# Half-width unit steps: input rows turned through the DRAM bounce and the VectorE transpose instead of TensorE, and the high half of the mid activations cast on ScalarE

A Trainium2 kernel in raw Bass, reviewed for correctness before it was run.

## The reference

~~~python
import numpy as np
import jax
import jax.numpy as jnp
def _softmax(x, axis=-1):
    return jax.nn.softmax(x, axis=axis)
def _gelu(x):
    return jax.nn.gelu(x, approximate=True)
def _silu(x):
    return jax.nn.silu(x)
def _sigmoid(x):
    return jax.nn.sigmoid(x)
def _layernorm(x, axis=-1, eps=1e-05):
    m = jnp.mean(x, axis=axis, keepdims=True)
    v = jnp.var(x, axis=axis, keepdims=True)
    return (x - m) / jnp.sqrt(v + eps)
def _scatter_add(tgt, idx, src, axis=0):
    return tgt.at[idx].add(src)
def _segment_sum(src, seg, n):
    return jax.ops.segment_sum(src, seg, n)
kernel_name = 'mk_adaln_ffn_d1_seqx_r4_ca6032'
def setup_inputs(seed: int=0):
    np.random.seed(seed)
    _w = jnp.asarray
    def _rec_inputs():
        import jax
        import jax.numpy as jnp
        _rk = jax.random.key(seed)
        x = -0.0003929 + 0.9999 * jax.random.normal(jax.random.fold_in(_rk, 1), (8, 512, 256), jnp.float32)
        _lenS = 512 - jax.random.randint(jax.random.fold_in(_rk, 7), (8,), 0, max(1, 512 // 4) + 1, jnp.int32)
        _lenS2 = 512 - jax.random.randint(jax.random.fold_in(_rk, 8), (8,), 0, max(1, 512 // 4) + 1, jnp.int32)
        cond_256 = -0.0209273 + 1.04763 * jax.random.normal(jax.random.fold_in(_rk, 11), (8, 64), jnp.float32)
        return (x, cond_256)
    x, cond_256 = _rec_inputs()
    def _L0_cond_setup():
        import jax, jax.numpy as jnp
        import numpy as np
        EPS = 1e-08
        def hamilton(q1, q2):
            w1, x1, y1, z1 = (q1[..., i, :] for i in range(4))
            w2, x2, y2, z2 = (q2[..., i, :] for i in range(4))
            w = w1 * w2 - x1 * x2 - y1 * y2 - z1 * z2
            x = w1 * x2 + x1 * w2 + y1 * z2 - z1 * y2
            y = w1 * y2 - x1 * z2 + y1 * w2 + z1 * x2
            z = w1 * z2 + x1 * y2 - y1 * x2 + z1 * w2
            return jnp.stack([w, x, y, z], axis=-2)
        def _normalize(q):
            return q / jnp.sqrt(jnp.sum(q * q, axis=0, keepdims=True) + EPS)
        key = jax.random.key(seed)
        k1, k2, k3, k4 = jax.random.split(key, 4)
        B, T, d_model = (4, 1024, 256)
        quat_dim = d_model // 4
        x = jax.random.normal(k1, (B, T, d_model), dtype=jnp.float32)
        q_left = jax.random.normal(k2, (4, quat_dim), dtype=jnp.float32)
        q_right = jax.random.normal(k3, (4, quat_dim), dtype=jnp.float32)
        spectral_gate = jax.random.uniform(k4, (1, 1, 1, quat_dim), dtype=jnp.float32)
        return {'x': x, 'q_left': q_left, 'q_right': q_right, 'spectral_gate': spectral_gate}
    _L0_cond_all = _L0_cond_setup()
    _L0_cond_in = {k: v for k, v in _L0_cond_all.items() if k in ('q_right', 'spectral_gate')}
    del _L0_cond_all
    def _L0_ffn_setup():
        import jax, jax.numpy as jnp
        import numpy as np
        D_IN, D_H, D_OUT = (256, 256, 256)
        D_MOE = 1024
        N_EXPERTS = 8
        TOP_K = 2
        key = jax.random.key(seed)
        ks = jax.random.split(key, 10)
        s = lambda d: 1.0 / np.sqrt(d)
        x = jax.random.normal(ks[0], (2, 512, D_IN), dtype=jnp.float32)
        W_in = jax.random.normal(ks[1], (D_IN, D_H), dtype=jnp.float32) * s(D_IN)
        b_in = jnp.zeros((D_H,), jnp.float32)
        W_gate = jax.random.normal(ks[2], (D_H, N_EXPERTS), dtype=jnp.float32) * s(D_H)
        b_gate = jnp.zeros((N_EXPERTS,), jnp.float32)
        W1 = jax.random.normal(ks[3], (N_EXPERTS, D_H, D_MOE), dtype=jnp.float32) * s(D_H)
        b1 = jnp.zeros((N_EXPERTS, D_MOE), jnp.float32)
        W2 = jax.random.normal(ks[4], (N_EXPERTS, D_MOE, D_H), dtype=jnp.float32) * s(D_MOE)
        b2 = jnp.zeros((N_EXPERTS, D_H), jnp.float32)
        W_out = jax.random.normal(ks[5], (D_H, D_OUT), dtype=jnp.float32) * s(D_H)
        b_out = jnp.zeros((D_OUT,), jnp.float32)
        return {'x': x, 'W_in': W_in, 'b_in': b_in, 'W_gate': W_gate, 'b_gate': b_gate, 'W1': W1, 'b1': b1, 'W2': W2, 'b2': b2, 'W_out': W_out, 'b_out': b_out}
    _L0_ffn_all = _L0_ffn_setup()
    _L0_ffn_in = {k: v for k, v in _L0_ffn_all.items() if k in ('W_in', 'b_in', 'W_gate', 'b_gate', 'W1', 'b1', 'W2', 'b2', 'W_out', 'b_out')}
    del _L0_ffn_all
    return {'x': x, 'cond_256': cond_256, 'L0_cond_q_right': _L0_cond_in['q_right'], 'L0_cond_spectral_gate': _L0_cond_in['spectral_gate'], 'L0_ffn_W_in': _L0_ffn_in['W_in'], 'L0_ffn_b_in': _L0_ffn_in['b_in'], 'L0_ffn_W_gate': _L0_ffn_in['W_gate'], 'L0_ffn_b_gate': _L0_ffn_in['b_gate'], 'L0_ffn_W1': _L0_ffn_in['W1'], 'L0_ffn_b1': _L0_ffn_in['b1'], 'L0_ffn_W2': _L0_ffn_in['W2'], 'L0_ffn_b2': _L0_ffn_in['b2'], 'L0_ffn_W_out': _L0_ffn_in['W_out'], 'L0_ffn_b_out': _L0_ffn_in['b_out']}
def reference(x, cond_256, L0_cond_q_right, L0_cond_spectral_gate, L0_ffn_W_in, L0_ffn_b_in, L0_ffn_W_gate, L0_ffn_b_gate, L0_ffn_W1, L0_ffn_b1, L0_ffn_W2, L0_ffn_b2, L0_ffn_W_out, L0_ffn_b_out):
    import jax
    import jax.numpy as jnp
    def _L0_cond_ref(x, q_left, q_right, spectral_gate):
        import jax, jax.numpy as jnp
        import numpy as np
        EPS = 1e-08
        def hamilton(q1, q2):
            w1, x1, y1, z1 = (q1[..., i, :] for i in range(4))
            w2, x2, y2, z2 = (q2[..., i, :] for i in range(4))
            w = w1 * w2 - x1 * x2 - y1 * y2 - z1 * z2
            x = w1 * x2 + x1 * w2 + y1 * z2 - z1 * y2
            y = w1 * y2 - x1 * z2 + y1 * w2 + z1 * x2
            z = w1 * z2 + x1 * y2 - y1 * x2 + z1 * w2
            return jnp.stack([w, x, y, z], axis=-2)
        def _normalize(q):
            return q / jnp.sqrt(jnp.sum(q * q, axis=0, keepdims=True) + EPS)
        B, T, d_model = x.shape
        quat_dim = d_model // 4
        x_quat = x.reshape(B, T, 4, quat_dim)
        x_spectral = jnp.fft.fft(x_quat, axis=1)
        x_filtered = jnp.fft.ifft(x_spectral * spectral_gate, axis=1).real.astype(x.dtype)
        q_left_n = _normalize(q_left)
        q_right_n = _normalize(q_right)
        conj_sign = jnp.array([1.0, -1.0, -1.0, -1.0], dtype=x.dtype)[:, None]
        q_right_conj = q_right_n * conj_sign
        x_right = hamilton(x_filtered, q_right_conj)
        x_rotated = hamilton(q_left_n, x_right)
        return x_rotated.reshape(B, T, d_model)
    def _L0_ffn_ref(x, W_in, b_in, W_gate, b_gate, W1, b1, W2, b2, W_out, b_out):
        import jax, jax.numpy as jnp
        import numpy as np
        D_IN, D_H, D_OUT = (256, 256, 256)
        D_MOE = 1024
        N_EXPERTS = 8
        TOP_K = 2
        B, S, _ = x.shape
        h = x @ W_in + b_in
        t = h.reshape(B * S, -1)
        logits = t @ W_gate + b_gate
        probs = jax.nn.softmax(logits, axis=-1)
        topv, topi = jax.lax.top_k(probs, TOP_K)
        topv = topv / jnp.sum(topv, axis=-1, keepdims=True)
        route = jnp.zeros_like(probs).at[jnp.arange(t.shape[0])[:, None], topi].set(topv)
        mid = jax.nn.relu(jnp.einsum('nd,edh->neh', t, W1) + b1)
        eout = jnp.einsum('neh,ehd->ned', mid, W2) + b2
        moe_out = jnp.einsum('ne,ned->nd', route, eout)
        out = moe_out.reshape(B, S, -1) @ W_out + b_out
        return out
    x = x + _L0_ffn_ref(_L0_cond_ref(x, cond_256, L0_cond_q_right, L0_cond_spectral_gate), L0_ffn_W_in, L0_ffn_b_in, L0_ffn_W_gate, L0_ffn_b_gate, L0_ffn_W1, L0_ffn_b1, L0_ffn_W2, L0_ffn_b2, L0_ffn_W_out, L0_ffn_b_out)
    return x
_drawn_inputs = setup_inputs
def setup_inputs(seed=0):
    import zlib
    import numpy as np
    out = dict(_drawn_inputs(seed))
    spreads = {'L0_ffn_b_in': (0.0, 0.1),
     'L0_ffn_b_gate': (0.0, 0.1),
     'L0_ffn_b1': (0.0, 0.1),
     'L0_ffn_b2': (0.0, 0.1),
     'L0_ffn_b_out': (0.0, 0.1)}
    factors = {}
    for name, (base, spread) in spreads.items():
        noise = np.random.default_rng([zlib.crc32(name.encode()), seed]).standard_normal(out[name].shape)
        drawn = base * np.exp(spread * noise) if base else spread * noise
        out[name] = jnp.asarray(drawn.astype(out[name].dtype))
    for name, factor in factors.items():
        out[name] = (out[name] * factor).astype(out[name].dtype)
    return out
~~~

## The kernel before

This version passed the check below.

Parts that the change does not touch are left out, as marked.

~~~python
import concourse.bass as bass
from concourse import mybir
from contextlib import ExitStack
def moe_program(nc, x, cond, q_right, gate, W_in, b_in, W_gate, b_gate, W1, b1, W2, b2, W_out, b_out, out):
    f32, f16, bf16, i32 = mybir.dt.float32, mybir.dt.float16, mybir.dt.bfloat16, mybir.dt.int32
    ALU, ACT, AX = mybir.AluOpType, mybir.ActivationFunctionType, mybir.AxisListType
    P = 128
    N, D = x.shape
    E, _, F = W1.shape
    KD, KF = D // P, F // P
    NT = N // P
    K = 2
    TS = 256
    H = TS // P
    NBIG = -((E * (TS - 1) - K * N) // TS)
    NUNIT = (K * N + E * (P - 1)) // P - NBIG * H
    NSTEP = NBIG + NUNIT
    NTILE = NBIG + (NUNIT + H - 1) // H
    NA = NBIG * H + NUNIT
    BROWS = NBIG * TS
    CH = D // 4
    NCOND = cond.shape[0]
    XG = 4
    NG = NT // XG
    NP = NT // 2
    LG = 2
    LQ4 = 4
    LT = NT // LG
    zbuf = nc.dram_tensor("z_by_token", (N, 2 * D), f16, kind="Internal").ap()
    rowbuf = nc.dram_tensor("rows_by_slot", (2 * TS, 2 * D), f16, kind="Internal").ap()
    ybuf = nc.dram_tensor("y_by_choice", (K * N + NA * P, D), f32, kind="Internal").ap()
    ctx = ExitStack()
    with ctx:
        def sb(name, shape, dt):
            return ctx.enter_context(nc.sbuf_tensor(name, shape, dt))
        def sem(name):
            return ctx.enter_context(nc.semaphore(name))
        bank = [ctx.enter_context(nc.psum_tensor(f"bank{i}", [P, 512], f32)) for i in range(8)]
        FB = [bank[i] for i in (0, 1, 6, 7)]
        XB = [bank[i] for i in (2, 3)]
        YB = [bank[i] for i in (4, 5)]
        LB = [bank[i] for i in (6, 7)]
        ENDB = [bank[i] for i in (3, 4)]
        TB = [bank[i] for i in (2, 3)]
        ZB = [bank[i] for i in (0, 1, 4, 6, 5)]
        NZ = len(ZB)
# ... lines 47 to 103 left out
        TE = NT * E
# ... lines 105 to 149 left out
        RAW = KD * F
# ... lines 151 to 158 left out
        MU = (2 * KF + 2 * KD) * TS
        midu = region[:, MU:MU + KF * TS].bitcast(f16).rearrange("p (s l b c) -> p s l b c", s=2, l=2, b=4)
        RG = (3 * KF + 2 * KD) * TS
# ... lines 162 to 164 left out
        RR = RG + 4 * H * D
# ... lines 166 to 171 left out
        CT = 2
        NS = NT // CT
        SF = CT * K * D
# ... lines 175 to 183 left out
        XC = NT // 4
# ... lines 185 to 241 left out
        s_g = [sem(f"rows_gathered{i}") for i in range(2)]
        s_bw = [sem(f"rows_bounced_out{i}") for i in range(2)]
        s_br = [sem(f"rows_bounced_in{i}") for i in range(2)]
        s_xv = sem("rows_turned")
        s_xp, s_xc = sem("rows_transposed"), sem("turned_rows_copied")
        s_f = [sem(f"first_rows_gathered{i}") for i in range(H)]
        s_r0p = sem("first_rows_transposed")
        s_r0h, s_r0l = sem("first_rows_high"), sem("first_rows_low")
        s_mp = sem("mid_product")
        s_mf = sem("mid_relu")
        s_mh, s_mq = sem("mid_high"), sem("mid_split")
        s_yp, s_ys = sem("y_product"), sem("y_ready")
        s_sc = [sem(f"rows_scattered{i}") for i in range(2)]
# ... lines 255 to 266 left out
        TH = NT // 2
        x_h, out_h, z_h = (a.rearrange("(h p t) d -> h p t d", h=2, p=P) for a in (x, out, zbuf))
        y_h = ybuf[0:K * N, :].rearrange("(h p t k) d -> h p t k d", h=2, p=P, k=K)
        def tokens(a, t, n):
            return a[t // TH][:, t % TH:t % TH + n]
        def quarter(j, i):
            if i < 2:
                return raw1[:, i, :], w1s[:, j, 0, i, :], w1s[:, j, 1, i, :], s12[:, j, 0:1].bitcast(f32)
            k = slice((i - 2) * KF // 2, (i - 1) * KF // 2)
            return tuple(a.rearrange("p k d -> p (k d)") for a in (raw2[:, k], w2s[:, j, 0, k], w2s[:, j, 1, k])
                         ) + (s12[:, j, 1:2].bitcast(f32),)
        def later(i, n):
            return not isinstance(i, int) or i >= n
        GT = (NBIG - 1) // E
        def rank_of(a):
            return max(a - 1, 0) // GT
        def phase(a):
            return a - 1 if a <= GT else (a - 1) % GT
        def first_step(a):
            return a if a < NBIG else NBIG + (a - NBIG) * H
        def halves(a):
            return H if a < NTILE - 1 else NA - (NTILE - 1) * H
        def last_step(a):
            return first_step(a) + (0 if a < NBIG else halves(a) - 1)
        def place(v):
            return (v, None) if v < NBIG else (NBIG + (v - NBIG) // H, (v - NBIG) % H)
        def rows_done(a):
            return 16 * (H * ((a + 1) // 2 - 1) + halves(a))
        def turned(v):
            return 1 if v == 1 else v - NBIG + 2
        def cols(v):
            return TS if v < NBIG else P
        def mid_at(v, l, b):
            return mids[:, v % 2, l, b, :] if v < NBIG else midu[:, v % 2, l, b, :]
        def tiles(eng, step):
            for a in range(GT + 1):
                step(a, a % 2, 0, a - 1, (a + 2) // 2)
            with eng.Fori(0, (E - 2) // 2) as g:
                for t in range(2 * GT):
                    step(g * (2 * GT) + (GT + 1 + t), (GT + 1 + t) % 2, g * 2 + (1 + t // GT), t % GT,
                         g * GT + (GT + 3 + t) // 2)
            for a in range((E - 1) * GT + 1, NBIG):
                step(a, a % 2, E - 1, a - (E - 1) * GT - 1, (a + 2) // 2)
        def combine(step):
            for i in range(NS):
                step(i, i % 2)
        def load_channels(eng, half):
            rows = slice(half * CH, (half + 1) * CH)
            with nc.allow_non_contiguous_dma(reason="a few hundred words, one per channel"):
                eng.dma_start(qsrc[rows, 4:4 + NCOND], cond.rearrange("c q -> q c")).then_inc(s_q, 16)
                eng.dma_start(qsrc[rows, 0:4], q_right.rearrange("c q -> q c")).then_inc(s_q, 16)
        def load_gate(eng, half):
            rows = slice(half * CH, (half + 1) * CH)
            with nc.allow_non_contiguous_dma(reason="one word per channel"):
                eng.dma_start(qsrc[rows, 4 + NCOND:5 + NCOND], gate.rearrange("c q -> q c")).then_inc(s_gt, 16)
        @block.sync
        def _(sp):
# ... lines 324 to 333 left out
                sp.dma_start(raw1[:], W1[bass.ds(e, 1)].rearrange("e (p k) f -> p (e k) f", p=P)).then_inc(s_w1, 16)
            def load_w2(j):
                e = sp.value_load(order_i[0:1, j:j + 1], min_val=0, max_val=E - 1)
                if j:
                    sp.wait_ge(s_wl, 4 * j)
                sp.dma_start(raw2[:], W2[bass.ds(e, 1)].rearrange("e (k p) f -> p (e k) f", p=P)).then_inc(s_w2, 16)
                sp.dma_start(b2b[:, j, :], b2[bass.ds(e, 1), :].rearrange("e d -> (e d)").partition_broadcast(P)
                             ).then_inc(s_w2, 16)
            def bounce(a):
                sp.wait_ge(s_g[a % 2], rows_done(a))
                if a >= 4:
                    sp.wait_ge(s_br[a % 2], 64 * (a // 2 - 1))
                rows = rowbuf[a % 2 * TS:(a % 2 + 1) * TS, :]
                sp.dma_start(rows.rearrange("(h p) d -> p h d", h=H), gx[:, a % 2]).then_inc(s_bw[a % 2], 16)
                sp.wait_ge(s_bw[a % 2], 16 * (a // 2))
                if a >= 4:
                    sp.wait_ge(s_xv, a - 3)
                for q in range(4):
                    sp.dma_start(gq[32 * q:32 * (q + 1), a % 2],
                                 rows.rearrange("(j i) (q c) -> q i j c", j=4 * H, q=4)[q]).then_inc(s_br[a % 2], 16)
            def load_residual(q):
                if q == 0:
                    sp.wait_ge(s_yp, NBIG)
                if q == 2:
                    sp.wait_ge(s_yp, NBIG + H)
                if q == NS // 2 - 2:
                    sp.wait_ge(s_mp, 4 * (NSTEP - 1))
                for i in range(2 * q, 2 * q + 2):
                    sp.dma_start(residual(i), tokens(x_h, i * CT, CT)).then_inc(s_xf[q], 16)
            def store_z(i):
                sp.wait_ge(s_zlo, i + 1)
                sp.dma_start(tokens(z_h, 2 * i, 2), zst[:, i].rearrange("p (t c) l k -> p t (c l k)", t=2)
                             ).then_inc(s_zst, 16)
            for i in range(2):
                store_z(i)
            sp.wait_ge(s_ord, 1)
            load_w1(0)
            load_w2(0)
            for i in range(2, NP):
                store_z(i)
            sp.wait_ge(s_f[H - 1], 16)
            load_w1(1)
            load_w2(1)
            for a in range(NTILE):
                if a + 2 < NBIG:
                    bounce(a + 2)
                if NBIG + 1 <= a < NBIG + NS // 2 - 1:
                    load_residual(a - NBIG - 1)
            for q in range(NS // 2 - 2, NS // 2):
                load_residual(q)
            for p in range(2):
                sp.wait_ge(s_sc[p], sum(16 * halves(a) for a in range(p, NTILE, 2)))
            for i in range(2):
                sp.dma_start(pairs(i)[:, 0:1], tokens(y_h, i * CT, 1)).then_inc(s_y0[i], 16)
            for i in range(2, NS):
                sp.dma_start(pairs(i), tokens(y_h, i * CT, CT)).then_inc(s_yi[i], 16)
            sp.wait_ge(s_o, NS - 1)
# ... lines 391 to 398 left out
        def _(pool):
            chain = [0]
            def link(ins):
                chain[0] += 1
                ins.then_inc(s_pc, 1)
                pool.wait_ge(s_pc, chain[0])
            g = nc.gpsimd
            link(g.memset(ident[:], 0.0))
            g.affine_select(out=ident[:], in_=ident[:], compare_op=ALU.not_equal, fill=1.0, base=0,
                            pattern=[[-1, P]], channel_multiplier=1).then_inc(s_id, 1)
            pool.wait_ge(s_id, 1)
            link(g.memset(mask[:], 0.0))
            link(g.affine_select(out=mask[:], in_=mask[:], compare_op=ALU.not_equal, fill=1.0, base=0,
# ... lines 412 to 415 left out
            link(g.affine_select(out=before[:], in_=before[:], compare_op=ALU.is_ge, fill=0.0, base=0,
                                 pattern=[[-1, P]], channel_multiplier=1))
            g.tensor_copy(ident16[:], ident[:])
            g.memset(ones[:], 1.0)
            g.memset(ones16[:], 1.0)
# ... lines 421 to 423 left out
            g.iota(iota_e[:], [[1, E]], base=-E, channel_multiplier=0, allow_small_or_imprecise_dtypes=True)
            g.iota(first_row[:, 0:NBIG], [[TS, NBIG]], base=0, channel_multiplier=0,
                   allow_small_or_imprecise_dtypes=True)
            g.iota(first_row[:, NBIG:NSTEP], [[P, NUNIT]], base=0, channel_multiplier=0,
                   allow_small_or_imprecise_dtypes=True)
            g.iota(t16[:], [[0, 2], [1, NT // 2]], base=1, channel_multiplier=NT // 2, allow_small_or_imprecise_dtypes=True)
# ... lines 430 to 435 left out
            g.memset(scan_keep[:, :, 0:1], 0.0).then_inc(s_const, 1)
            pool.wait_ge(s_b3f, 16)
            for q in range(3):
                link(g.tensor_copy(b3r[:, q, :], b3f[:, q, :]))
# ... lines 440 to 447 left out
            def table(j):
                e = pool.value_load(order_i[0:1, j:j + 1], min_val=0, max_val=E - 1)
                pool.wait_ge(s_s, j + 1)
                hx = hf[:, 0:1]
                u, low, k2, k3, k4, k5 = (kk[:, i, j:j + 1] for i in range(6))
# ... lines 453 to 465 left out
            def gather(a):
                for h in range(halves(a)):
                    at = src[:, 1, a * H + h:a * H + h + 1]
                    g.indirect_dma_start(out=gx[:, a % 2, h, :], out_offset=None, in_=zbuf,
                                         in_offset=bass.IndirectOffsetOnAxis(ap=at, axis=0)
                                         ).then_inc(s_g[a % 2] if a else s_f[h], 16)
            def scatter(a):
                for h in range(halves(a)):
                    pool.wait_ge(s_ys, first_step(a) + 1 + (h if a >= NBIG else 0))
                    at = dst[:, a * H + h:a * H + h + 1]
                    g.indirect_dma_start(out=ybuf, out_offset=bass.IndirectOffsetOnAxis(ap=at, axis=0),
                                         in_=ysb[:, a % 2, h, :], in_offset=None).then_inc(s_sc[a % 2], 16)
            pool.wait_ge(s_idx, 1)
            pool.wait_ge(s_zst, 16 * NP)
            gather(0)
            gather(1)
            pool.wait_ge(s_ho, 1)
            table(0)
            for a in range(NTILE):
                if a + 2 < NTILE:
                    if a == 0:
                        pool.wait_ge(s_r0p, 1)
                    else:
                        if a == 1 or a >= NBIG:
                            pool.wait_ge(s_xp, turned(last_step(a)))
                        else:
                            pool.wait_ge(s_bw[a % 2], 16 * (a // 2))
                    gather(a + 2)
                if a < NBIG and phase(a) == 2 and rank_of(a) + 1 < E:
                    table(rank_of(a) + 1)
                if a:
                    scatter(a - 1)
            scatter(NTILE - 1)
            for i in range(NS - 2):
                pool.wait_ge(s_o, i + 1)
                pool.dma_start(tokens(out_h, i * CT, CT), residual(i)).then_inc(s_st, 16)
        @block.scalar
        def _(act):
# ... lines 504 to 506 left out
            act.dma_start(brow[E * KF:E * KF + KD, :], b_in.rearrange("(k p) -> k p", p=P)).then_inc(s_brow, 16)
            for half in range(2):
                load_gate(act, half)
            act.dma_start(wgr[:], W_gate.rearrange("(k p) n -> p k n", p=P)).then_inc(s_small, 16)
            act.dma_start(bgr[:], b_gate.rearrange("(a e) -> a e", a=1)).then_inc(s_small, 16)
# ... lines 512 to 515 left out
            def copy_xt(i):
                act.wait_ge(s_xtp, i + 1)
                s.activation(xt_sb[:, i].rearrange("p t k c -> p (t k c)"), TB[i % 2][:], ACT.Copy
                             ).then_inc(s_xt, 1)
            def exp(g):
                act.wait_ge(s_ml, g + 1)
                t = slice(g * LT, (g + 1) * LT)
                s.activation(ex[:, t], dl[:, t], ACT.Exp).then_inc(s_exp, 1)
            def z_out(i):
                act.wait_ge(s_zpr, i + 1)
                s.activation(zst[:, i, :, 0, :], ZB[i % NZ][:].rearrange("p (c k) -> p c k", k=KD), ACT.Copy,
                             scale=sx[:, 0:1].bitcast(f32)).then_inc(s_zc, 1)
            def w1_squares(j):
# ... lines 529 to 535 left out
            def piece(j, i):
                act.wait_ge(s_s, j + 1)
                raw, high, _, scale = quarter(j, i)
                s.activation(high, raw, ACT.Copy, scale=scale).then_inc(s_wh, 1)
            def load_w1(j):
                e = act.value_load(order_i[0:1, j:j + 1], min_val=0, max_val=E - 1)
# ... lines 542 to 549 left out
            def copy_logits(g):
                act.wait_ge(s_lgp, g + 1)
                s.activation(lgt[:, g], LB[g][:], ACT.Copy).then_inc(s_lgc, 1)
            for i in range(NP // 2):
                copy_xt(i)
# ... lines 555 to 568 left out
                z_out(i)
                if i == 8:
                    w1_squares(0)
                if i == 10:
                    w2_squares(0)
            for i in range(4):
                piece(0, i)
            act.wait_ge(s_te, 1)
            act.wait_ge(s_ho, 1)
            act.wait_ge(s_r0p, 1)
            s.activation(xsr[:, 0, 0:KD].rearrange("p m t -> p (m t)"), XB[0][:].bitcast(f16)[:, 0:KD * TS], ACT.Copy
                         ).then_inc(s_r0h, 1)
            def copy_rows(v):
                act.wait_ge(s_xp, turned(v))
                a, half = place(v)
                n = cols(v)
                rows = slice(0, TS) if half is None else slice(half * P, (half + 1) * P)
                s.activation(xsr[:, a % 2, :, rows],
                             XB[v % 2][:].bitcast(f16)[:, 0:2 * KD * n].rearrange("p (m t) -> p m t", m=2 * KD),
                             ACT.Copy).then_inc(s_xc, 1)
            def step(v):
                r = act.value_load(tile_e[0:1, v:v + 1], min_val=0, max_val=E - 1)
                n, j = cols(v), rank_of(v)
                if v < NBIG and (v == 0 or phase(v) == 0 and rank_of(v) > 0):
                    act.wait_ge(s_tab, j + 1)
                for b in range(4):
                    act.wait_ge(s_mp, v * 4 + (b + 1))
                    if v:
                        act.wait_ge(s_mq, v * 4 + (b - 3))
                    for c in range(2):
                        f = 2 * b + c
                        m = s.activation(midf[:, b, c * n:(c + 1) * n], FB[b][:, c * n:(c + 1) * n], ACT.Relu,
                                         bias=b1p[:, bass.ds(r, 1), f:f + 1].rearrange("p e c -> p (e c)"),
                                         scale=cbits[:, 0, 1, bass.ds(r, 1)].bitcast(f32))
                    m.then_inc(s_mf, 1)
                    if b == 1 and (v == 0 or NBIG <= v + 1 < NSTEP):
                        copy_rows(v + 1)
                if v < NBIG and j + 1 < E:
                    if phase(v) == 0:
                        w1_squares(j + 1)
                        w2_squares(j + 1)
                    if 0 < phase(v) < 3:
                        for i in range(2):
                            piece(j + 1, 2 * (phase(v) - 1) + i)
                    if phase(v) == 1 and j + 2 < E:
                        load_w1(j + 2)
                    if phase(v) == 2 and j + 2 < E:
                        load_w2(j + 2)
            for v in range(NSTEP):
                step(v)
            def copy_mix(i, par):
                act.wait_ge(s_zp, i + 1)
                if i >= 2:
                    act.wait_ge(s_op, i - 1)
                s.activation(zt[:, par].rearrange("p t k c -> p (t k c)"), bank[par][:], ACT.Copy).then_inc(s_zt, 1)
            def scale_first(i, par):
                if i >= 2:
# ... lines 626 to 629 left out
                for t in range(CT):
                    if i < 2:
                        act.wait_ge(s_y0[i] if t == 0 else s_yi[i], 16)
                    s.activation(y1r[:, par, t, :], pairs(i)[:, t, 0, :], ACT.Copy,
                                 scale=route[:, 0, i * CT + t:i * CT + t + 1]).then_inc(s_y1, 1)
                if i >= 1:
                    copy_mix(i - 1, 1 - par)
            for p in range(2):
                act.wait_ge(s_sc[p], sum(16 * halves(a) for a in range(p, NTILE, 2)))
            for i in range(2):
                act.dma_start(pairs(i)[:, 1:2], tokens(y_h, i * CT + 1, 1)).then_inc(s_yi[i], 16)
# ... lines 641 to 643 left out
        def _(dve):
# ... lines 645 to 650 left out
            def bc(ap, shape):
                return ap.to_broadcast(shape)
            link(v.memset(sgn[:], 1.0))
            flat = sgn[:].rearrange("p r m -> p (r m)")
            for at, n in ((1, 3), (7, 1), (9, 1), (14, 1)):
                v.memset(flat[:, at:at + n], -1.0)
            for rows, at, n in ((slice(0, CH), 17, 3), (slice(0, CH), 23, 1), (slice(CH, P), 18, 1),
                                (slice(CH, P), 21, 1)):
                last = v.memset(flat[rows, at:at + n], -1.0)
            link(last)
            dve.wait_ge(s_q, 16 * 4)
            def row(first, rows, r):
                t = qsrc[rows, first:first + 4].rearrange("p (c d) -> p c d", d=2)
                return t[:, ::(-1 if r & 2 else 1), ::(-1 if r & 1 else 1)]
# ... lines 665 to 856 left out
            NB = NT // 2
# ... lines 858 to 896 left out
            def rank_at(v_):
                return dve.value_load(tile_e[0:1, v_:v_ + 1], min_val=0, max_val=E - 1)
            def y_out(v_):
                a, half = place(v_)
                r = ranks[v_] if v_ in ranks else rank_at(v_)
                dve.wait_ge(s_yp, v_ + 1)
                if a >= 2:
                    dve.wait_ge(s_sc[a % 2], a // 2 * (16 * H))
                for h in range(H) if half is None else (half,):
                    o = h if half is None else 0
                    last = v.scalar_tensor_tensor(ysb[:, a % 2, h, :], YB[v_ % 2][:, o * D:(o + 1) * D],
                                                  cbits[:, 1, 1, bass.ds(r, 1)].bitcast(f32),
# ... lines 909 to 911 left out
            def copy_w1(v_):
                u = v_ - NBIG
                if v_ < NSTEP:
                    r = ranks[v_]
                    if u < 2:
                        dve.wait_ge(s_wl, 4 * E)
                    else:
                        dve.wait_ge(s_mp, 4 * (v_ - 1))
                    v.tensor_copy(w1u[:, u % 2].rearrange("p l k f -> p (l k f)"),
                                  w1s[:, bass.ds(r, 1)].rearrange("p e l k f -> p (e l k f)")
                                  ).then_inc(s_wu[u % 2], 1)
            def step(a):
                n, j = 2 * cols(a), rank_of(a)
                if NBIG - 2 <= a < NSTEP - 2:
                    ranks[a + 2] = rank_at(a + 2)
                for b in range(4):
                    dve.wait_ge(s_mf, a * 4 + (b + 1))
                    v.tensor_copy(mid_at(a, 0, b), midf[:, b, 0:n]).then_inc(s_mh, 1)
                    dve.wait_ge(s_mh, a * 4 + (b + 1))
                    v.tensor_tensor(mid_at(a, 1, b), midf[:, b, 0:n], mid_at(a, 0, b),
                                    ALU.subtract).then_inc(s_mq, 1)
                    if b == 1 and 2 <= a + 1 < NBIG:
                        dve.wait_ge(s_br[(a + 1) % 2], 64 * ((a + 1) // 2))
                        v.transpose(xsv[:, (a + 1) % 2].rearrange("p j l k i -> p j (l k) i"),
                                    gq[:, (a + 1) % 2].rearrange("p j (c m) -> p j m c", m=2 * KD)).then_inc(s_xv, 1)
                    if a < NBIG and b == 2 and phase(a) == 1 and j + 1 < E:
                        powers(j + 1, XB[a % 2][:, 0:2])
                if a < NBIG and 0 < phase(a) < 3 and j + 1 < E:
                    for i in range(2):
                        piece(j + 1, 2 * (phase(a) - 1) + i)
                if a:
                    y_out(a - 1)
                else:
                    shares()
            def add_bias(i):
                dve.wait_ge(s_xf[i // 2], 16 * 2)
                v.tensor_tensor(residual(i), residual(i), bc(boutb[:].unsqueeze(1), [P, CT, D]), ALU.add
                                ).then_inc(s_xb, 1)
            dve.wait_ge(s_te, 1)
            dve.wait_ge(s_r0p, 1)
            v.tensor_copy(xsr[:, 0, KD:2 * KD].rearrange("p m t -> p (m t)"), XB[1][:].bitcast(f16)[:, 0:KD * TS]
                          ).then_inc(s_r0l, 1)
            dve.wait_ge(s_tab, 1)
            dve.wait_ge(s_late, 16 * 2)
            for a in range(NSTEP):
                step(a)
                if a >= NBIG - 2:
                    copy_w1(a + 2)
                i = a - NBIG - 2 * H - 2
                if 0 <= i < NS - NS // 4:
                    add_bias(i)
            y_out(NSTEP - 1)
            for i in range(NS - NS // 4, NS):
                add_bias(i)
# ... lines 966 to 988 left out
        def _(pe):
            mm, tr = nc.tensor.matmul, nc.tensor.transpose
            NR = E * KF + KD
# ... lines 992 to 994 left out
            pe.wait_ge(s_brow, 16 * 2)
            tr(bank[7][:, 0:NR], brow[:], ident[0:NR, 0:NR]).then_inc(s_btp, 1)
            def x_pair(i):
                g = 2 * i // XG
# ... lines 999 to 1057 left out
            for ki in range(KD):
                for kd in range(KD):
                    mm(bank[7][:, 128 + ki * E:128 + (ki + 1) * E], wefft[:, kd, ki * P:(ki + 1) * P], wgr[:, kd, :],
                       start=(kd == 0), stop=(kd == KD - 1))
            pe.wait_ge(s_rep, 1)
            for kd in range(KD):
                mm(bank[7][:, 192:192 + E], binrep[:, kd, :], wgr[:, kd, :], start=(kd == 0), stop=False)
            mm(bank[7][:, 192:192 + E], ones[0:1, :], bgr[:], start=False, stop=True).then_inc(s_wgp, 1)
            for i in range(5, 8):
                x_pair(i)
            def norms(j, at):
                pe.wait_ge(s_sq1, j + 1)
                pe.wait_ge(s_sq2, j + 1)
                mm(at, ones[:], wss[:], start=True, stop=True).then_inc(s_sp, 1)
            pe.wait_ge(s_wg, 1)
            logits_half(0)
# ... lines 1074 to 1078 left out
            pe.wait_ge(s_xmx, NG + 1)
            tr(bank[5][0:1, 0:P], xmax[:, NG + 1:NG + 2], ident[:]).then_inc(s_xm1, 1)
            logits_t(1)
            pe.wait_ge(s_b3, 1)
# ... lines 1083 to 1086 left out
            pe.wait_ge(s_wsq, 1)
            mm(bank[5][:, 256:256 + E + 2], ones[:], bss[:], start=True, stop=True)
            mm(bank[5][:, 192:193], ones[0:1, :], xtop[:], start=True, stop=True).then_inc(s_xm3, 1)
            for i in range(2, NP):
                z_pair(i)
                if i == 2:
                    pe.wait_ge(s_m, LG)
                    m_et = m16[:].rearrange("p e t -> p (e t)")
                    mm(TB[0][:, 0:E * NT], before[:], m_et, start=True, stop=True)
                    mm(TB[0][:, E * NT:2 * E * NT], ones16[:], m_et, start=True, stop=True).then_inc(s_rank, 1)
                if i == 13:
                    norms(0, TB[1][:, 0:2])
                    rows_of_slots(0)
            rows_of_slots(1)
            def w1_at(e, l, k, c):
                return w1s[:, bass.ds(e, 1), l, k, c * P:(c + 1) * P].rearrange("p e f -> p (e f)")
            def w2_at(e, l, c):
                return w2s[:, bass.ds(e, 1), l, c, :].rearrange("p e f -> p (e f)")
            def turn_tile(par, count):
                pe.wait_ge(s_g[par], count * (16 * H))
                for h in range(H):
                    for m in range(2 * KD):
                        last = tr(XB[par][:].bitcast(f16)[:, m * TS + h * P:m * TS + (h + 1) * P],
                                  gxv[:, par, h, :, m], ident16[:])
                last.then_inc(s_xp, 1)
            def turn_unit(v):
                a, h = place(v)
                pe.wait_ge(s_g[a % 2], rows_done(a))
                for m in range(2 * KD):
                    last = tr(XB[v % 2][:].bitcast(f16)[:, m * P:(m + 1) * P],
                              gxv[:, a % 2, h, :, m], ident16[:])
                last.then_inc(s_xp, 1)
            def first_layer(a, par, e, count, rank=None, read=None):
                if isinstance(a, int) and a == 0:
                    pe.wait_ge(s_r0h, 1)
                    pe.wait_ge(s_r0l, 1)
                elif isinstance(a, int) and a == 1:
                    pe.wait_ge(s_xc, 1)
                else:
                    pe.wait_ge(s_xv, a - 1)
                early = isinstance(a, int) and a < 2
                rows = [xs[:, par, l, k, :] if early else xsv[:, par, :, l, k, :] for l in range(2) for k in range(KD)]
                for b in range(4):
                    if later(a, 1):
                        pe.wait_ge(s_mf, a * 4 + (b - 3))
                    for c in range(2):
                        o = FB[b][:, c * TS:(c + 1) * TS]
                        for k in range(KD):
                            w = w1_at(e, 0, k, 2 * b + c)
                            mm(o, w, rows[k], start=(k == 0), stop=False)
                            mm(o, w, rows[KD + k], start=False, stop=False)
                            last = mm(o, w1_at(e, 1, k, 2 * b + c), rows[k], start=False, stop=(k == KD - 1))
                    last.then_inc(s_mp, 1)
                    if b == 1:
                        if rank is not None:
                            norms(rank, XB[par][:, 0:2])
                        if read is not None:
                            pe.wait_ge(s_s, read)
                        if isinstance(a, int) and a == 0:
                            turn_tile(1, count)
                        if isinstance(a, int) and a == NBIG - 1:
                            turn_unit(NBIG)
            def first_unit(v):
                u, par = v - NBIG, place(v)[0] % 2
                rows = slice(place(v)[1] * P, (place(v)[1] + 1) * P)
                pe.wait_ge(s_xc, turned(v))
                pe.wait_ge(s_wu[u % 2], u // 2 + 1)
                for b in range(4):
                    pe.wait_ge(s_mf, v * 4 + (b - 3))
                    for c in range(2):
                        o = FB[b][:, c * P:(c + 1) * P]
                        f = slice((2 * b + c) * P, (2 * b + c + 1) * P)
                        for k in range(KD):
                            mm(o, w1u[:, u % 2, 0, k, f], xs[:, par, 0, k, rows], start=(k == 0), stop=False)
                            mm(o, w1u[:, u % 2, 0, k, f], xs[:, par, 1, k, rows], start=False, stop=False)
                            last = mm(o, w1u[:, u % 2, 1, k, f], xs[:, par, 0, k, rows], start=False,
                                      stop=(k == KD - 1))
                    last.then_inc(s_mp, 1)
                    if b == 1 and v + 1 < NSTEP:
                        turn_unit(v + 1)
            def second_unit(v, e):
                pe.wait_ge(s_ys, v - 1)
                for b in range(4):
                    pe.wait_ge(s_mq, v * 4 + (b + 1))
                    for c in range(2):
                        f = 2 * b + c
                        for l, w in ((0, 0), (1, 0), (0, 1)):
                            last = mm(YB[v % 2][:, 0:D], midu[:, v % 2, l, b, c * P:(c + 1) * P], w2_at(e, w, f),
                                      start=(f == 0 and l == 0 and w == 0), stop=(f == KF - 1 and w == 1))
                last.then_inc(s_yp, 1)
            def second_layer(a, par, e):
                if later(a, 2):
                    pe.wait_ge(s_ys, a - 1)
                for b in range(4):
                    pe.wait_ge(s_mq, a * 4 + (b + 1))
                    for c in range(2):
                        f = 2 * b + c
                        for l, w in ((0, 0), (1, 0), (0, 1)):
                            for h in range(H):
                                last = mm(YB[par][:, h * D:(h + 1) * D],
                                          mids[:, par, l, b, c * TS + h * P:c * TS + (h + 1) * P], w2_at(e, w, f),
                                          start=(f == 0 and l == 0 and w == 0 and h == 0),
                                          stop=(f == KF - 1 and w == 1), skip_group_check=True)
                last.then_inc(s_yp, 1)
            def expert(a):
                return pe.value_load(tile_e[0:1, bass.ds(a, 1)], min_val=0, max_val=E - 1)
            def tile(a, par, g, t, turns):
                e = expert(a)
                if isinstance(a, int) and a == 0 or t == 0:
                    pe.wait_ge(s_wl, g * 4 + 2)
                split = not isinstance(a, int) or g + 1 < E
                first_layer(a, par, e, turns, g + 1 if t == 1 and split else None, g + 2 if t == 2 and split else None)
                if later(a, 1):
                    last = expert(a - 1)
                    if isinstance(a, int) and a == 1 or t == 1:
                        pe.wait_ge(s_wl, g * 4 + 4)
                    second_layer(a - 1, 1 - par, last)
            for h in range(H):
                pe.wait_ge(s_f[h], 16)
                for m in range(2 * KD):
                    at = m % KD * TS + h * P
                    last = tr(XB[m // KD][:].bitcast(f16)[:, at:at + P], gxv[:, 0, h, :, m], ident16[:])
            last.then_inc(s_r0p, 1)
            pe.wait_ge(s_te, 1)
            tiles(pe, tile)
            for v in range(NBIG, NSTEP):
                first_unit(v)
                if v == NBIG:
                    second_layer(v - 1, (v - 1) % 2, expert(v - 1))
                else:
                    second_unit(v - 1, expert(v - 1))
            second_unit(NSTEP - 1, expert(NSTEP - 1))
# ... lines 1219 to 1246 left out
_ARGS = ['x', 'cond_256', 'L0_cond_q_right', 'L0_cond_spectral_gate', 'L0_ffn_W_in', 'L0_ffn_b_in', 'L0_ffn_W_gate',
         'L0_ffn_b_gate', 'L0_ffn_W1', 'L0_ffn_b1', 'L0_ffn_W2', 'L0_ffn_b2', 'L0_ffn_W_out', 'L0_ffn_b_out']
def kernel(**inputs):
# ... lines 1250 to 1255 left out
    for name in _ARGS:
# ... lines 1257 to 1262 left out
        args.append(nc.dram_tensor(f"in_{name}", a.shape, _mybir.dt.from_np(a.dtype), kind="ExternalInput").ap())
    shape = _np.shape(inputs['x'])
    out = nc.dram_tensor("out_0", (shape[0] * shape[1], shape[2]), _mybir.dt.float32, kind="ExternalOutput").ap()
# ... lines 1266 to 1269 left out
~~~

## The change

The 128-row unit steps at the end of the expert loop take their transposed input rows by the path the 256-row tiles already use: bounce through `rowbuf`, then a 32x32 VectorE transpose into `xsv`. This removes the TensorE `turn_unit` transposes and the ScalarE `copy_rows` evacuations from the tail. To pay VectorE back for the added transposes, ScalarE now writes the fp16 high half of `midu` in unit steps, and VectorE keeps only the subtraction for the low half. The gather, bounce and transpose waits are extended to cover all tiles, including the last one, which holds a single unit.

~~~diff
--- before.py
+++ after.py
@@ -291,10 +291,8 @@
         def place(v):
             return (v, None) if v < NBIG else (NBIG + (v - NBIG) // H, (v - NBIG) % H)
         def rows_done(a):
             return 16 * (H * ((a + 1) // 2 - 1) + halves(a))
-        def turned(v):
-            return 1 if v == 1 else v - NBIG + 2
         def cols(v):
             return TS if v < NBIG else P
         def mid_at(v, l, b):
             return mids[:, v % 2, l, b, :] if v < NBIG else midu[:, v % 2, l, b, :]
@@ -342,16 +340,17 @@
             def bounce(a):
                 sp.wait_ge(s_g[a % 2], rows_done(a))
                 if a >= 4:
                     sp.wait_ge(s_br[a % 2], 64 * (a // 2 - 1))
-                rows = rowbuf[a % 2 * TS:(a % 2 + 1) * TS, :]
-                sp.dma_start(rows.rearrange("(h p) d -> p h d", h=H), gx[:, a % 2]).then_inc(s_bw[a % 2], 16)
+                n = halves(a)
+                rows = rowbuf[a % 2 * TS:a % 2 * TS + n * P, :]
+                sp.dma_start(rows.rearrange("(h p) d -> p h d", h=n), gx[:, a % 2, 0:n]).then_inc(s_bw[a % 2], 16)
                 sp.wait_ge(s_bw[a % 2], 16 * (a // 2))
                 if a >= 4:
-                    sp.wait_ge(s_xv, a - 3)
+                    sp.wait_ge(s_xv, last_step(a - 2) - 1)
                 for q in range(4):
-                    sp.dma_start(gq[32 * q:32 * (q + 1), a % 2],
-                                 rows.rearrange("(j i) (q c) -> q i j c", j=4 * H, q=4)[q]).then_inc(s_br[a % 2], 16)
+                    sp.dma_start(gq[32 * q:32 * (q + 1), a % 2, 0:4 * n],
+                                 rows.rearrange("(j i) (q c) -> q i j c", j=4 * n, q=4)[q]).then_inc(s_br[a % 2], 16)
             def load_residual(q):
                 if q == 0:
                     sp.wait_ge(s_yp, NBIG)
                 if q == 2:
@@ -374,9 +373,9 @@
             sp.wait_ge(s_f[H - 1], 16)
             load_w1(1)
             load_w2(1)
             for a in range(NTILE):
-                if a + 2 < NBIG:
+                if a + 2 < NTILE:
                     bounce(a + 2)
                 if NBIG + 1 <= a < NBIG + NS // 2 - 1:
                     load_residual(a - NBIG - 1)
             for q in range(NS // 2 - 2, NS // 2):
@@ -485,10 +484,10 @@
                 if a + 2 < NTILE:
                     if a == 0:
                         pool.wait_ge(s_r0p, 1)
                     else:
-                        if a == 1 or a >= NBIG:
-                            pool.wait_ge(s_xp, turned(last_step(a)))
+                        if a == 1:
+                            pool.wait_ge(s_xp, 1)
                         else:
                             pool.wait_ge(s_bw[a % 2], 16 * (a // 2))
                     gather(a + 2)
                 if a < NBIG and phase(a) == 2 and rank_of(a) + 1 < E:
@@ -577,16 +576,15 @@
             act.wait_ge(s_ho, 1)
             act.wait_ge(s_r0p, 1)
             s.activation(xsr[:, 0, 0:KD].rearrange("p m t -> p (m t)"), XB[0][:].bitcast(f16)[:, 0:KD * TS], ACT.Copy
                          ).then_inc(s_r0h, 1)
-            def copy_rows(v):
-                act.wait_ge(s_xp, turned(v))
-                a, half = place(v)
-                n = cols(v)
-                rows = slice(0, TS) if half is None else slice(half * P, (half + 1) * P)
-                s.activation(xsr[:, a % 2, :, rows],
-                             XB[v % 2][:].bitcast(f16)[:, 0:2 * KD * n].rearrange("p (m t) -> p m t", m=2 * KD),
-                             ACT.Copy).then_inc(s_xc, 1)
+            def copy_rows():
+                act.wait_ge(s_xp, 1)
+                s.activation(xsr[:, 1].rearrange("p m t -> p (m t)"), XB[1][:].bitcast(f16)[:, 0:2 * KD * TS], ACT.Copy
+                             ).then_inc(s_xc, 1)
+            def cast_mid(v, b):
+                act.wait_ge(s_mf, v * 4 + b + 1)
+                s.activation(mid_at(v, 0, b), midf[:, b, 0:2 * P], ACT.Copy).then_inc(s_mh, 1)
             def step(v):
                 r = act.value_load(tile_e[0:1, v:v + 1], min_val=0, max_val=E - 1)
                 n, j = cols(v), rank_of(v)
                 if v < NBIG and (v == 0 or phase(v) == 0 and rank_of(v) > 0):
@@ -600,10 +598,14 @@
                         m = s.activation(midf[:, b, c * n:(c + 1) * n], FB[b][:, c * n:(c + 1) * n], ACT.Relu,
                                          bias=b1p[:, bass.ds(r, 1), f:f + 1].rearrange("p e c -> p (e c)"),
                                          scale=cbits[:, 0, 1, bass.ds(r, 1)].bitcast(f32))
                     m.then_inc(s_mf, 1)
-                    if b == 1 and (v == 0 or NBIG <= v + 1 < NSTEP):
-                        copy_rows(v + 1)
+                    if b == 1 and v == 0:
+                        copy_rows()
+                    if v >= NBIG and b:
+                        cast_mid(v, b - 1)
+                if v >= NBIG:
+                    cast_mid(v, 3)
                 if v < NBIG and j + 1 < E:
                     if phase(v) == 0:
                         w1_squares(j + 1)
                         w2_squares(j + 1)
@@ -925,16 +927,19 @@
                 if NBIG - 2 <= a < NSTEP - 2:
                     ranks[a + 2] = rank_at(a + 2)
                 for b in range(4):
                     dve.wait_ge(s_mf, a * 4 + (b + 1))
-                    v.tensor_copy(mid_at(a, 0, b), midf[:, b, 0:n]).then_inc(s_mh, 1)
+                    if a < NBIG:
+                        v.tensor_copy(mid_at(a, 0, b), midf[:, b, 0:n]).then_inc(s_mh, 1)
                     dve.wait_ge(s_mh, a * 4 + (b + 1))
                     v.tensor_tensor(mid_at(a, 1, b), midf[:, b, 0:n], mid_at(a, 0, b),
                                     ALU.subtract).then_inc(s_mq, 1)
-                    if b == 1 and 2 <= a + 1 < NBIG:
-                        dve.wait_ge(s_br[(a + 1) % 2], 64 * ((a + 1) // 2))
-                        v.transpose(xsv[:, (a + 1) % 2].rearrange("p j l k i -> p j (l k) i"),
-                                    gq[:, (a + 1) % 2].rearrange("p j (c m) -> p j m c", m=2 * KD)).then_inc(s_xv, 1)
+                    if b == 1 and 2 <= a + 1 < NSTEP:
+                        t, half = place(a + 1)
+                        j8 = slice(0, 4 * H) if half is None else slice(4 * half, 4 * half + 4)
+                        dve.wait_ge(s_br[t % 2], 64 * (t // 2))
+                        v.transpose(xsv[:, t % 2, j8].rearrange("p j l k i -> p j (l k) i"),
+                                    gq[:, t % 2, j8].rearrange("p j (c m) -> p j m c", m=2 * KD)).then_inc(s_xv, 1)
                     if a < NBIG and b == 2 and phase(a) == 1 and j + 1 < E:
                         powers(j + 1, XB[a % 2][:, 0:2])
                 if a < NBIG and 0 < phase(a) < 3 and j + 1 < E:
                     for i in range(2):
@@ -1108,15 +1113,8 @@
                     for m in range(2 * KD):
                         last = tr(XB[par][:].bitcast(f16)[:, m * TS + h * P:m * TS + (h + 1) * P],
                                   gxv[:, par, h, :, m], ident16[:])
                 last.then_inc(s_xp, 1)
-            def turn_unit(v):
-                a, h = place(v)
-                pe.wait_ge(s_g[a % 2], rows_done(a))
-                for m in range(2 * KD):
-                    last = tr(XB[v % 2][:].bitcast(f16)[:, m * P:(m + 1) * P],
-                              gxv[:, a % 2, h, :, m], ident16[:])
-                last.then_inc(s_xp, 1)
             def first_layer(a, par, e, count, rank=None, read=None):
                 if isinstance(a, int) and a == 0:
                     pe.wait_ge(s_r0h, 1)
                     pe.wait_ge(s_r0l, 1)
@@ -1143,28 +1141,24 @@
                         if read is not None:
                             pe.wait_ge(s_s, read)
                         if isinstance(a, int) and a == 0:
                             turn_tile(1, count)
-                        if isinstance(a, int) and a == NBIG - 1:
-                            turn_unit(NBIG)
             def first_unit(v):
                 u, par = v - NBIG, place(v)[0] % 2
-                rows = slice(place(v)[1] * P, (place(v)[1] + 1) * P)
-                pe.wait_ge(s_xc, turned(v))
+                j4 = slice(place(v)[1] * 4, place(v)[1] * 4 + 4)
+                pe.wait_ge(s_xv, v - 1)
                 pe.wait_ge(s_wu[u % 2], u // 2 + 1)
                 for b in range(4):
                     pe.wait_ge(s_mf, v * 4 + (b - 3))
                     for c in range(2):
                         o = FB[b][:, c * P:(c + 1) * P]
                         f = slice((2 * b + c) * P, (2 * b + c + 1) * P)
                         for k in range(KD):
-                            mm(o, w1u[:, u % 2, 0, k, f], xs[:, par, 0, k, rows], start=(k == 0), stop=False)
-                            mm(o, w1u[:, u % 2, 0, k, f], xs[:, par, 1, k, rows], start=False, stop=False)
-                            last = mm(o, w1u[:, u % 2, 1, k, f], xs[:, par, 0, k, rows], start=False,
+                            mm(o, w1u[:, u % 2, 0, k, f], xsv[:, par, j4, 0, k, :], start=(k == 0), stop=False)
+                            mm(o, w1u[:, u % 2, 0, k, f], xsv[:, par, j4, 1, k, :], start=False, stop=False)
+                            last = mm(o, w1u[:, u % 2, 1, k, f], xsv[:, par, j4, 0, k, :], start=False,
                                       stop=(k == KD - 1))
                     last.then_inc(s_mp, 1)
-                    if b == 1 and v + 1 < NSTEP:
-                        turn_unit(v + 1)
             def second_unit(v, e):
                 pe.wait_ge(s_ys, v - 1)
                 for b in range(4):
                     pe.wait_ge(s_mq, v * 4 + (b + 1))
~~~

## The check

The check is the build for the chip, then a run in the instruction-level simulator with its race detector on. The run must end, and the outputs must be finite and agree with the reference within bounds. The ways it can end:

A. it passes
B. a data race: two accesses to the same memory (SBUF, PSUM or DRAM) that nothing orders, a PSUM bank conflict among them
C. a semaphore race: a wait that different increments can meet, or an increment or clear that is not ordered with a wait and can change what the wait sees
D. deadlock or hang: instructions wait on each other for ever, whether the build finds the cycle, the simulator stops, or the run times out
E. NaN or inf turns up in an output or on the way
F. wrong values: finite, but they differ from the reference by more than the check allows
G. a read of memory that was never written or still holds another tile's data, or an access out of bounds
H. the build refuses the kernel: no space, an operand or instruction that the hardware rules do not allow, or a check of the builder such as low-precision accumulation
I. the chip stops the program with an error

## The review, before the run

Constants: N=4096, NBIG=25, NUNIT=21, NSTEP=46, NTILE=36, NA=71, GT=3. Tile 35 has one half. Unit v=25 is (25,0) and v=45 is (35,0).

**Bounce and gather counts.** Safe.
- `rows_done(35)` is 16*(2*17+1)=560, which matches 17 full odd tiles plus one half.
- `s_br` grows by 64 per bounce even when n=1, since four DMAs are still issued. The wait `64 * (t // 2)` gives 768 for tile 25 (odd tiles 3..25, twelve of them) and 1088 for tile 35.
- A new gather into `gx` waits on `s_bw[a % 2]` at `16 * (a // 2)`, after the bounce write has read that buffer.
- `rowbuf` reuse is held by `s_br`.

**`s_xv`.** Safe. Step v's transpose is increment v-1.
- `first_unit` waits `v - 1`.
- `gq` reuse waits `last_step(a - 2) - 1`; for a=27 that is 25, the transpose of step 26.
- Overwriting `xsv` follows `s_mf`, hence `s_mp`, hence the earlier first layer's reads.

**Layout.** Safe. `j4` and `j8` select 4*32=128 rows of the half. The `xsv[:, par, j4, l, k, :]` operand has the same form as the big-step operand. The n=1 rearrange gives j=4, i=32.

**Progress.** No cycle was found. DVE's `add_bias` at step 31+2q needs SP past `bounce(28+q)`, which needs `s_xv` of 27+2q. DVE has already reached 31+2q there. ScalarE's casts trail its relus by one bank and themselves wait only on ScalarE's own relus.

**`midf` and `midu`.** Safe within the unit steps.
- A cast waits on its own relu through `s_mf`.
- VectorE's subtract waits on `s_mh`. TensorE waits on `s_mq`, which follows it.
- Overwriting `midu[:, v % 2]` follows `s_mp` of step v, which comes after `second_unit(v-2)` in TensorE order.

**`s_mh` at the handover from step 24 to step 25.** This place deserves the least trust. The semaphore now has two producers: VectorE for a<25 (`v.tensor_copy(mid_at(a, 0, b), ...).then_inc(s_mh, 1)`) and ScalarE from step 25 on (`s.activation(mid_at(v, 0, b), ...).then_inc(s_mh, 1)`). VectorE's own counts end at 100.

The first ScalarE increment, `cast_mid(25, 0)`, is issued in iteration b=1 of step 25. By then ScalarE has waited for `s_mq` only to 25*4+(1-3)=98, the subtract of step 24, b=1.

Its `s_mp` wait of 102 adds `first_unit(25)`, which waited for `s_xv` of 24. That transpose also sits at b=1 of VectorE's step 24. `s_wu[0]` comes from `copy_w1(25)`, after step 23. `second_layer(24)`, which would wait for `s_mq` up to 100, comes after `first_unit(25)` on TensorE.

Nothing therefore orders ScalarE's increment after VectorE's copies of step 24, b=2 and b=3. VectorE's wait for 99 can be met by 98 plus `cast_mid(25, 0)`. Its wait for 100 can also be met by one of ScalarE's increments: `cast_mid(25, 0)` needs only `s_mq` of 98. In either case the subtract could read `mids` before its own copy has landed. The Trainium skill's VectorE page says program order on that engine does not make a read after write safe, so this wait is needed.

By timing VectorE is probably ahead: 24 matmuls, the relus and a cast stand before ScalarE's increment. Values would likely be right in one run. A detector that reasons about order should still object.

**`residual` memory.** The slots are not shown. `load_residual` waits only on `s_yp` and `s_mp`. If a slot overlays `gq`, now live until VectorE's step 44, the load would race with the bounce or the transpose. For example, `s_mp` of 180 does not cover the transpose of step 45.

**Numerics.** The same relu output is cast to fp16 on another engine and the subtract is unchanged. No concern.

Chances: A 27%, B 13%, C 51%, D 3%, E 1%, F 2%, G 1%, H 1%, I 1%.

Forecast: C

## The result

The version failed with a semaphore race.

~~~text
SemaphoreRace: Activation (I-3845) increments semaphore 187:mid_high from 100 to 101 and is not ordered after DVE (I-7246)'s wait for it >= 99, which can be met by DVE (I-7244) (incremented it to 99) and also by this update: on hardware the wait may pass after either.
~~~

## The repair

A later version passed the same check. Against the failing version:

~~~diff
--- before.py
+++ after.py
@@ -244,18 +244,19 @@
         s_br = [sem(f"rows_bounced_in{i}") for i in range(2)]
         s_xv = sem("rows_turned")
         s_xp, s_xc = sem("rows_transposed"), sem("turned_rows_copied")
         s_f = [sem(f"first_rows_gathered{i}") for i in range(H)]
         s_r0p = sem("first_rows_transposed")
         s_r0h, s_r0l = sem("first_rows_high"), sem("first_rows_low")
         s_mp = sem("mid_product")
         s_mf = sem("mid_relu")
         s_mh, s_mq = sem("mid_high"), sem("mid_split")
+        s_uh = sem("unit_mid_high")
         s_yp, s_ys = sem("y_product"), sem("y_ready")
         s_sc = [sem(f"rows_scattered{i}") for i in range(2)]
         s_yi = [sem(f"pairs_loaded{i}") for i in range(NS)]
         s_y0 = [sem(f"first_pair_halves_loaded{i}") for i in range(2)]
         s_y1 = sem("first_choice_scaled")
         s_z = sem("choices_mixed")
         s_zp = sem("mix_transposed")
         s_zt = sem("mix_copied")
         s_op = sem("out_product")
@@ -577,19 +578,19 @@
             act.wait_ge(s_r0p, 1)
             s.activation(xsr[:, 0, 0:KD].rearrange("p m t -> p (m t)"), XB[0][:].bitcast(f16)[:, 0:KD * TS], ACT.Copy
                          ).then_inc(s_r0h, 1)
             def copy_rows():
                 act.wait_ge(s_xp, 1)
                 s.activation(xsr[:, 1].rearrange("p m t -> p (m t)"), XB[1][:].bitcast(f16)[:, 0:2 * KD * TS], ACT.Copy
                              ).then_inc(s_xc, 1)
             def cast_mid(v, b):
                 act.wait_ge(s_mf, v * 4 + b + 1)
-                s.activation(mid_at(v, 0, b), midf[:, b, 0:2 * P], ACT.Copy).then_inc(s_mh, 1)
+                s.activation(mid_at(v, 0, b), midf[:, b, 0:2 * P], ACT.Copy).then_inc(s_uh, 1)
             def step(v):
                 r = act.value_load(tile_e[0:1, v:v + 1], min_val=0, max_val=E - 1)
                 n, j = cols(v), rank_of(v)
                 if v < NBIG and (v == 0 or phase(v) == 0 and rank_of(v) > 0):
                     act.wait_ge(s_tab, j + 1)
                 for b in range(4):
                     act.wait_ge(s_mp, v * 4 + (b + 1))
                     if v:
                         act.wait_ge(s_mq, v * 4 + (b - 3))
@@ -924,19 +925,21 @@
                                   ).then_inc(s_wu[u % 2], 1)
             def step(a):
                 n, j = 2 * cols(a), rank_of(a)
                 if NBIG - 2 <= a < NSTEP - 2:
                     ranks[a + 2] = rank_at(a + 2)
                 for b in range(4):
                     dve.wait_ge(s_mf, a * 4 + (b + 1))
                     if a < NBIG:
                         v.tensor_copy(mid_at(a, 0, b), midf[:, b, 0:n]).then_inc(s_mh, 1)
-                    dve.wait_ge(s_mh, a * 4 + (b + 1))
+                        dve.wait_ge(s_mh, a * 4 + (b + 1))
+                    else:
+                        dve.wait_ge(s_uh, (a - NBIG) * 4 + (b + 1))
                     v.tensor_tensor(mid_at(a, 1, b), midf[:, b, 0:n], mid_at(a, 0, b),
                                     ALU.subtract).then_inc(s_mq, 1)
                     if b == 1 and 2 <= a + 1 < NSTEP:
                         t, half = place(a + 1)
                         j8 = slice(0, 4 * H) if half is None else slice(4 * half, 4 * half + 4)
                         dve.wait_ge(s_br[t % 2], 64 * (t // 2))
                         v.transpose(xsv[:, t % 2, j8].rearrange("p j l k i -> p j (l k) i"),
                                     gq[:, t % 2, j8].rearrange("p j (c m) -> p j m c", m=2 * KD)).then_inc(s_xv, 1)
                     if a < NBIG and b == 2 and phase(a) == 1 and j + 1 < E:
~~~

## Which parts matter

Each of these was run through the same check:

- only the part of the repair at lines 253 to 253 (from `s_yp, s_ys = sem("y_product"), sem("y_ready")`) of the failing version: failed with a semaphore race, as before
- the repair without its part at lines 586 to 586 (from `s.activation(mid_at(v, 0, b), midf[:, b, 0:2 * P], ACT.Copy).then_inc(`) of the failing version: failed with a semaphore race, as before
- the repair without its part at lines 933 to 933 (from `dve.wait_ge(s_mh, a * 4 + (b + 1))`) of the failing version: deadlocked ("DeadlockException: Deadlock detected! / simulate(): machine quiescent with 6 timeline(s) still parked — deadlock: /   core 0 I-1245: parked on SemWait { wait: SyncWait { sync_type: semaphore, id: 191, ant_name: Some("y_ready"), wait_mode: sem_ge_imm, wait_value: Some(25), wait_reg: None }, receive_overhead_ns: 8 }")

## Why

**The fault.** The change gives the semaphore `mid_high` (`s_mh`) a second producer. For steps below NBIG = 25, VectorE still runs `v.tensor_copy(mid_at(a, 0, b), midf[:, b, 0:n]).then_inc(s_mh, 1)`. From step 25 on, ScalarE runs `s.activation(mid_at(v, 0, b), midf[:, b, 0:2 * P], ACT.Copy).then_inc(s_mh, 1)`. VectorE waits on the running total in both ranges with `dve.wait_ge(s_mh, a * 4 + (b + 1))`. Short of the full sum, a total of equal increments says which have arrived only if the rest are ordered after the wait or after the increments it counts.

**The arithmetic.** VectorE makes 25 * 4 = 100 increments, so ScalarE's first one, `cast_mid(25, 0)`, is the message's "from 100 to 101". The wait for 99 is step 24, b = 2, since 24 * 4 + 3 = 99.

`cast_mid(25, 0)` is issued in iteration b = 1 of ScalarE's step 25. What does and does not hold it back is the following:

- `act.wait_ge(s_mq, v * 4 + (b - 3))` asks for 98, the subtract of step 24, b = 1.
- `act.wait_ge(s_mp, v * 4 + (b + 1))` asks for 102, which puts it behind the start of `first_unit(25)`.
- `first_unit(25)` waits for `s_xv` of 24. That is the transpose VectorE issues at b = 1 of step 24.
- `second_layer(24)`, which would wait for `s_mq` up to 100, comes after `first_unit(25)` on TensorE.

All that holds it back ends by b = 1 of step 24. Nothing orders the cast after VectorE's wait at b = 2. The count can therefore go from 98 to 99 by VectorE's copy or by ScalarE's cast, and the subtract may run without its own copy having landed. By the same reading the wait for 100 is open to `cast_mid(25, 0)`, or to `cast_mid(25, 1)`, which needs only `s_mq` of 99. The message names only the wait for 99.

In the run the order was harmless: the cast's increment came after all 100 of VectorE's. The checker objects to the missing order.

**The repair.** A new semaphore `s_uh` counts only ScalarE's casts, and `s_mh` counts only VectorE's copies. VectorE waits on `s_uh` with `(a - NBIG) * 4 + (b + 1)` in unit steps. Each wait now has one producer that increments in order, so this cures the ambiguity and does not merely silence the check.

The runs of parts show that the pieces belong together:

- The declaration alone changes nothing, and the race remains.
- Without the edit to `cast_mid`, ScalarE still increments `s_mh`, and the same kind of failure appears.
- Without the edit to VectorE's wait, the kernel deadlocks. In VectorE's step 25 the wait for `s_mh` >= 101 at b = 0 comes first, and `y_out(a - 1)`, which produces y for step 24, comes after the loop over b. No increment past 100 exists any more, so VectorE stops there.

The printed waiter wants `y_ready` >= 25. That value fits the Pool's `scatter(24)`, since `first_step(24) + 1` is 25. `second_unit(26)` on TensorE also asks for 25, but it lies behind `second_unit(25)`, which needs `s_mq` of 101. So the Pool waits for VectorE's `y_out(24)`, and VectorE waits for an increment that nobody issues. The message does not name the engine, so this match is read from the code.

The wider bounce, the `s_xv` counts, the gather waits, the transpose of half tiles and the matmul operands are the same in the passing version. They have no part in this failure.

**Not settled.** A single semaphore with ScalarE held at `s_mq` >= 100 before its first cast would, by the code, also order the two; not run. No run shows a wrong value from the race.

## On a chip

Harm is possible: if ScalarE's cast completes before VectorE's copy of step 24, b = 2 or 3, the subtract can read the old contents of `mids` and write a wrong low half. The Trainium skill's page "VectorE: DVE Perf Modes" states that consecutive operations on that engine may read stale data without a semaphore, and the tool message says that on hardware the wait may pass after either. The window looks narrow by the code, since 24 matmuls, relus and the cast itself lie between VectorE's transpose at b = 1 and ScalarE's increment, and no run here shows it being hit.

## The review in hindsight

The forecast was right, and for the cause that the tool reports. The deciding step was to ask how far ScalarE has waited when it first touches the shared semaphore: "By then ScalarE has waited for `s_mq` only to 25*4+(1-3)=98". The review then followed the other path, through `s_mp`, `first_unit(25)` and `s_xv`, to the same point in VectorE's step 24. It also saw that `second_layer(24)` comes too late on TensorE to help.

Its sentence "VectorE's wait for 99 can be met by 98 plus `cast_mid(25, 0)`" matches the wait and the update in the message. Its guess that VectorE would be ahead in time is confirmed, for the simulated run, by "from 100 to 101". It kept timing apart from order and did not let the likely timing excuse the missing edge.

The doubt about `residual` memory overlaying `gq` was not borne out: the passing version keeps those loads and waits unchanged.

## What to carry to other kernels

When a change moves part of a counted job to another engine, list every producer of the semaphore on both sides of the handover. Then take the new producer's first increment and find the last wait of the old range that it is ordered after; every later wait of the old range may be met by either producer, unless the new increment is ordered after the old increments which that wait counts. A semaphore for each producer, with the wait rebased to that producer's own count, removed the doubt here, but the increments and the waits must move together: changing only the increments deadlocked here, and changing only the waits left the race.
